# A change to a kernel

A Trainium2 kernel in raw Bass. Each change is traced through the code before it is run; then its result is given, and at the end why.

## The inputs

The reference program's inputs, by name, type and shape:

~~~text
x: float32 [1250, 1024]
src: int32 [21250]
dst: int32 [21250]
edge_weight: float32 [21250]
L0_gnn_bias: float32 [1024]
L1_gnn_rms_w: float32 [1024]
L1_gnn_W_down: float32 [1024, 256]
L1_gnn_Wl: float32 [256, 256]
L1_gnn_Wr: float32 [256, 256]
L1_gnn_att: float32 [4, 64]
L1_gnn_W_up: float32 [256, 1024]
L2_gnn_W: float32 [1024, 1024]
L2_gnn_b: float32 [1024]
L3_gnn_W_self0: float32 [1024, 1024]
L3_gnn_W_neigh0: float32 [1024, 1024]
L3_gnn_b0: float32 [1024]
L3_gnn_W_self1: float32 [1024, 1024]
L3_gnn_W_neigh1: float32 [1024, 1024]
L3_gnn_b1: float32 [1024]
~~~

## The kernel

This version passes the check below. Parts that the changes do not touch are left out, as marked.

~~~python
from contextlib import ExitStack
import concourse.bass as bass
from concourse import mybir
DT = mybir.dt
F32, F32R, I32 = DT.float32, DT.float32r, DT.int32
ALU = mybir.AluOpType
ACT = mybir.ActivationFunctionType
AX = mybir.AxisListType
P = 128
NODES, EDGES = 1250, 21250
FEAT, HID, HEADS = 1024, 256, 4
HEAD_DIM = HID // HEADS
BLOCKS = -(-NODES // P)
ROWS = BLOCKS * P
KB = FEAT // P
HALF = 512
PART = P // 2
QUAD = HALF // P
PAIR = 2 * P
SUB = 55
SUBS = -(-NODES // SUB)
SUB_TILES = 8
WINDOW = SUB_TILES * P
GROUP = 32
ROW_GROUPS = 6
FINE = 8
ROW_FINES = GROUP // FINE * ROW_GROUPS
ROW_EDGES = GROUP * ROW_GROUPS
ROUNDS = -(-P * ROW_EDGES // WINDOW)
EDGES_HELD = (ROUNDS + 1) * WINDOW + P * ROW_EDGES
CELL = 11
CELL_VIEW = 2 * P
CELL_COLS = CELL * BLOCKS
BATCH = 4
BATCHES = -(-NODES // (CELL * BATCH))
CELLS = BATCH * BATCHES
WEIGHT_BATCHES = -(-FEAT // (CELL * BATCH))
CELL_ROUNDS = -(-P * ROW_EDGES // CELL_VIEW)
FIELDS = 3
KH = HID // P
QUADS = SUB_TILES // QUAD
FAR_EDGE = 32768.0
NO_NODE = 4 * ROWS
EPS = 1e-5
RMS_EPS = 1e-6
SLOPE = 0.2
BOUND = 40.0
BIG_ROOT = 2.0 ** 50
class Memory:
    def __init__(self, nc, ctx, stage):
        self.nc, self.ctx, self.stage, self.named, self.gathered = nc, ctx, stage, [], []
    def sb(self, name, shape, dtype=F32, side=None):
        return self.ctx.enter_context(self.nc.sbuf_tensor(f"{self.stage}_{name}", shape, dtype, side=side))
    def ps(self, name, shape):
        return self.ctx.enter_context(self.nc.psum_tensor(f"{self.stage}_{name}", shape, F32))
    def sem(self, name):
        self.named.append(self.ctx.enter_context(self.nc.semaphore(f"{self.stage}_{name}")))
        return self.named[-1]
    def sems(self, name, n=2):
        return [self.sem(f"{name}{i}") for i in range(n)]
    def block(self, gpsimd_works=False):
        self.ctx.callback(self.clear)
        return self.ctx.enter_context(self.nc.Block(no_gpsimd_drain=not gpsimd_works))
    def clear(self):
        numbers = sorted(sem.num for sem in self.named)
        ends = [n for n in numbers if n + 1 not in numbers]
        if self.gathered:
            low = min(sem.num for sem in self.gathered)
            self.nc.gpsimd.dma_reset(range(low, low + len(self.gathered)))
        for first, last in zip([n for n in numbers if n - 1 not in numbers], ends):
            self.nc.gpsimd.sem_clear(range(first, last + 1))
        self.nc.all_engine_barrier(sem_only=True)
def setup(nc, io, g, edge_fields):
    with ExitStack() as ctx:
        m = Memory(nc, ctx, "setup")
        iota_i = m.sb("iota_i", [P, ROWS], I32)
        row_i = m.sb("row_i", [P, 1], I32)
        node_i = m.sb("node_i", [P, SUBS], I32)
        start_i = m.sb("start_i", [P, ROW_FINES], I32)
        row = m.sb("row", [P, 1])
        lower = m.sb("lower", [P, 1])
        held_row = m.sb("held_row", [P, 2])
        att = m.sb("att", [P, KH])
        dst_held = m.sb("dst_held", [P, ROW_FINES, FINE], I32)
        spans = m.sb("spans", [P, 2, ROW_GROUPS])
        starts = m.sb("starts", [P, 2, ROW_GROUPS])
        fine_spans = m.sb("fine_spans", [P, 2, ROW_FINES])
        fine_starts = m.sb("fine_starts", [P, 2, ROW_FINES])
        cell_nodes = m.sb("cell_nodes", [P, 2, CELLS])
        cell_hit = m.sb("cell_hit", [P, 2, CELLS, ROW_GROUPS])
        sub_nodes = m.sb("sub_nodes", [P, 2, SUBS])
        sub_hit = m.sb("sub_hit", [P, 2, SUBS, ROW_FINES])
        found = [m.sb(f"found{n}", [P, P]) for n in range(3)]
        most = [m.sb(f"most{n}", [P, 1]) for n in range(3)]
        cell_first = m.sb("cell_first", [P, 1])
        cell_span = m.sb("cell_span", [P, 1])
        edge_limits = m.sb("edge_limits", [1, 2 * SUBS])
        rounds = m.sb("rounds", [1, 2])
        found_t = [m.ps(f"found_t{n}", [P, P]) for n in range(3)]
        most_t = [m.ps(f"most_t{n}", [1, P]) for n in range(2)]
        ranges_loaded, att_loaded, made, ident_step = (
            m.sem(n) for n in "ranges_loaded att_loaded made ident_step".split())
        found_ready, found_turned, most_ready, most_turned = (
            m.sem(n) for n in "found_ready found_turned most_ready most_turned".split())
        one_ready, row_made, fields_landed = m.sem("one_ready"), m.sem("row_made"), m.sem("fields_landed")
        m.gathered = [fields_landed]
        block = m.block(gpsimd_works=True)
        @block.sync
        def _(sp):
            sp.dma_start(dst_held[:, :, :].rearrange("p g n -> p (g n)"), io["dst_by_row"])\
                .then_inc(ranges_loaded, 16)
            sp.dma_start(att[:, :], io["att_cols"]).then_inc(att_loaded, 16)
        @block.gpsimd
        def _(pool):
            pool.iota(iota_i[:, :], pattern=[[1, ROWS]], base=0, channel_multiplier=0).then_inc(made, 1)
            pool.iota(row_i[:, :], pattern=[[0, 1]], base=0, channel_multiplier=1).then_inc(made, 1)
            pool.iota(node_i[:, :], pattern=[[SUB, SUBS]], base=0, channel_multiplier=1).then_inc(made, 1)
            pool.iota(start_i[:, :], pattern=[[FINE, ROW_FINES]], base=0, channel_multiplier=ROW_EDGES)\
                .then_inc(made, 1)
            pool.memset(g["ident"][:, :], 0.0).then_inc(ident_step, 1)
            pool.wait_ge(ident_step, 1)
            pool.affine_select(out=g["ident"][:, :], in_=g["ident"][:, :], compare_op=ALU.not_equal,
                               fill=1.0, base=0, pattern=[[-1, P]], channel_multiplier=1).then_inc(made, 1)
            pool.wait_ge(row_made, 1)
            gather_fields(nc, g, edge_fields, fields_landed)
            pool.wait_ge(fields_landed, 16)
        @block.scalar
        def _(act):
            act.wait_ge(one_ready, 1)
            for part in range(2):
                nc.scalar.activation(g["counts_t"][:, part * BLOCKS // 2:(part + 1) * BLOCKS // 2, :],
                                     g["one"][:, :].unsqueeze(2).to_broadcast([P, BLOCKS // 2, ROWS]), ACT.Copy,
                                     scale=0.0)
            for part in range(2):
                clear_weights(nc, g, part)
        @block.vector
        def _(dve):
            nc.vector.memset(g["one"][:, :], 1.0).then_inc(one_ready, 1)
            nc.vector.memset(g["eps"][:, :], EPS)
            nc.vector.memset(g["rms_eps"][:, :], RMS_EPS)
            nc.vector.memset(g["att_rows"][:, :, :], 0.0)
            for n in range(3):
                nc.vector.memset(found[n][:, :], 0.0)
            dve.wait_ge(made, 5)
            nc.vector.tensor_copy(g["iota"][:, :], iota_i[:, :])
            nc.vector.tensor_copy(row[:, :], row_i[:, :])
            nc.vector.tensor_copy(fine_starts[:, 0, :], start_i[:, :])
            nc.vector.tensor_copy(starts[:, 0, :],
                                  start_i[:, :].rearrange("p (r f) -> p r f", f=GROUP // FINE)[:, :, 0])
            nc.vector.tensor_copy(cell_nodes[:, 0, :],
# ... lines 151 to 257 left out
def gather_fields(nc, g, edge_fields, landed):
    nc.gpsimd.indirect_dma_start(g["fields"][:, :, :].rearrange("g e f -> g (e f)"), None,
                                 edge_fields.rearrange("(r n) f -> r (n f)", n=GROUP),
                                 bass.IndirectOffsetOnAxis(g["cell_row"][0:CELLS, :], 0)).then_inc(landed, 16)
def clear_weights(nc, g, part):
    span = slice(part * WEIGHT_BATCHES // 2, (part + 1) * WEIGHT_BATCHES // 2)
    return nc.scalar.activation(g["weights_held"][0:CELL_COLS, span, :],
                                g["one"][0:CELL_COLS, :].unsqueeze(2)
                                .to_broadcast([CELL_COLS, WEIGHT_BATCHES // 2, BATCH * P]), ACT.Copy, scale=0.0)
def load_table(nc, g, function):
    nc.scalar.activation(g["table_loaded"][:, :], g["one"][:, :], function)
def build_graph(nc, g, edge_fields, wt_d, w_hi, w_lo, xt_first, xt_d):
    COUNT_LAG, FILL = 1, 8
# ... lines 271 to 312 left out
            def load_weights(k):
                sp.dma_start(w_lo[:, k, :].bitcast(F32), wt_d[k * P:(k + 1) * P, 0:FEAT]).then_inc(raw_ready[k], 16)
# ... lines 315 to 366 left out
            def add_counts(b):
                nodes = slice(b * BATCH * CELL, (b + 1) * BATCH * CELL)
                held = g["counts_t"][:, :, nodes]
                dve.wait_ge(counted, b + 1)
                nc.vector.tensor_tensor(held, count_ps[b % 2][:, :].rearrange("p (n a) -> p a n", a=BLOCKS),
                                        held.bitcast(F32), ALU.add).then_inc(added, 1)
            def add_weights(b):
                held = g["weights_held"][0:CELL_COLS, b, :]
                dve.wait_ge(cells_done, b + 1)
                nc.vector.tensor_tensor(held, weight_ps[b % 2][:, :], held, ALU.add).then_inc(weight_out, 1)
# ... lines 377 to 410 left out
            def split_weights(k):
                act.wait_ge(raw_ready[k], 16)
                nc.scalar.activation(w_hi[:, k, :], w_lo[:, k, :].bitcast(F32), ACT.Copy)
# ... lines 414 to 417 left out
                    if high_at[k] == b:
                        split_weights(k)
            act.wait_ge(rooted, 1)
            nc.scalar.activation(g["root"][:, :], g["degree"][:, :], ACT.Sqrt, bias=g["one"][:, :])\
                .then_inc(rooted, 1)
        @block.tensor
        def _(pe):
            for n, (held, made) in enumerate(((key, key_made), (part, part_made))):
                pe.wait_ge(made, 1)
                for t in range(2):
                    nc.tensor.transpose(turn_ps[0][:, (2 * n + t) * CELLS:(2 * n + t + 1) * CELLS],
                                        held[:, t * P:(t + 1) * P], g["ident"][0:CELLS, 0:CELLS])\
                        .then_inc(fields_turned, 1)
            for t in range(2):
                nc.tensor.transpose(turn_ps[1][:, t * CELLS:(t + 1) * CELLS], weight[:, t * P:(t + 1) * P],
                                    g["ident"][0:CELLS, 0:CELLS]).then_inc(weight_turned, 1)
            def add_cells(b):
                s = b % 2
                pe.wait_ge(src_ready, b + 1)
                pe.wait_ge(key_ready, b + 1)
                if b >= 2:
                    pe.wait_ge(added, b - 1)
                for c in range(BATCH):
                    for t in range(2):
                        last = nc.tensor.matmul(count_ps[s][:, c * CELL_COLS:(c + 1) * CELL_COLS],
                                                src_hot[s][:, 2 * c + t, :], key_hot[s][:, 2 * c + t, :],
                                                start=(t == 0), stop=(t == 1))
                last.then_inc(counted, 1)
                if b < WEIGHT_BATCHES:
                    pe.wait_ge(weighted_ready, b + 1)
                    if b >= 2:
                        pe.wait_ge(weight_out, b - 1)
                    for c in range(BATCH):
                        for t in range(2):
                            last = nc.tensor.matmul(weight_ps[s][:, c * P:(c + 1) * P],
                                                    key_hot[s][:, 2 * c + t, :].bitcast(F32),
                                                    src_weight[s][:, 2 * c + t, :], start=(t == 0), stop=(t == 1))
                    last.then_inc(cells_done, 1)
                else:
                    pe.wait_ge(counted, b + 1)
                    pe.sem_inc(cells_done, 1)
            def add_degrees(j):
                pe.wait_ge(added, whole_at[j])
                for a in range(BLOCKS):
                    last = nc.tensor.matmul(degree_ps[:, j, :], g["counts_t"][:, a, j * P:(j + 1) * P], ones[:, :],
                                            start=(a == 0), stop=(a == BLOCKS - 1))
                last.then_inc(degrees_summed, 1)
            def fill(n):
                for _ in range(n):
                    nc.tensor.matmul(turn_ps[1][:, 0:PAIR], picked(g, 0, 2), picked(g, 0, 4), start=True, stop=True)
            pe.wait_ge(weight_kept, 1)
            for b in range(BATCHES + 1):
                if b < BATCHES:
                    add_cells(b)
                if WEIGHT_BATCHES <= b < BATCHES:
                    fill(FILL)
                for j in range(BLOCKS):
                    if whole_at[j] + COUNT_LAG + 1 == b:
                        add_degrees(j)
            for j in range(BLOCKS):
                if whole_at[j] + COUNT_LAG + 1 > BATCHES:
                    add_degrees(j)
            fill(2 * FILL)
def picked(g, first, end):
    return g["pick"][:, first:end, :].rearrange("p x n -> p (x n)")
def rows(dram, tile):
    return dram[bass.ds(tile * P, P), :]
class WeightSplit:
    def __init__(self, m, name, dram, width, blocks=KB, scale=None):
        self.dram, self.width, self.blocks, self.scale = dram, width, blocks, scale
        self.slots = blocks
        self.hi = m.sb(f"{name}_hi", [P, blocks, width], F32R)
        self.lo = m.sb(f"{name}_lo", [P, blocks, width], F32R)
        self.raw = m.sb(f"{name}_raw", [P, self.slots, width])
        self.raw_ready = m.sems(f"{name}_raw_ready", self.slots)
        self.raw_free = m.sem(f"{name}_raw_free")
        self.hi_ready = m.sem(f"{name}_hi_ready")
    def load(self, sp):
        for k in range(self.blocks):
            if k >= self.slots:
                sp.wait_ge(self.raw_free, k - self.slots + 1)
            sp.dma_start(self.raw[:, k % self.slots, :], self.dram[k * P:(k + 1) * P, :])\
                .then_inc(self.raw_ready[k % self.slots], 16)
    def high(self, act, nc, blocks=None):
        for k in blocks or range(self.blocks):
            act.wait_ge(self.raw_ready[k % self.slots], 16 * (k // self.slots + 1))
            scale = 1.0 if self.scale is None else self.scale[:, k:k + 1]
            nc.scalar.activation(self.hi[:, k, :], self.raw[:, k % self.slots, :], ACT.Copy, scale=scale)\
                .then_inc(self.hi_ready, 1)
    def low(self, dve, nc):
        for k in range(self.blocks):
            dve.wait_ge(self.hi_ready, k + 1)
            scale = 1.0 if self.scale is None else self.scale[:, k:k + 1]
            nc.vector.scalar_tensor_tensor(out=self.lo[:, k, :], in0=self.raw[:, k % self.slots, :], scalar=scale,
                                           in1=self.hi[:, k, :].bitcast(F32), op0=ALU.mult,
                                           op1=ALU.subtract).then_inc(self.raw_free, 1)
    def wait(self, pe, k):
        pe.wait_ge(self.raw_free, k + 1)
def product(nc, out, hi, lo, split, width=FEAT):
    step = min(width, HALF)
    for k in range(split.blocks):
        split.wait(nc.tensor, k)
        for t, (x, w) in enumerate(((hi, split.hi), (hi, split.lo), (lo, split.hi))):
            for a in range(0, width, step):
                last = nc.tensor.matmul(out[:, a:a + step], x[:, k, :], w[:, k, a:a + step],
                                        start=(k == 0 and t == 0),
                                        stop=(k == split.blocks - 1 and t == 2))
    return last
class Norm:
    def __init__(self, m):
        self.stats = m.sb("ln_stats", [P, 2, 6])
        self.mean_var = m.sb("ln_mean_var", [P, 2])
        self.rstd = m.sb("ln_rstd", [P, 1])
        self.var_ready, self.std_ready = m.sem("ln_var_ready"), m.sem("ln_std_ready")
    def root(self, act, nc, g, n):
        act.wait_ge(self.var_ready, n)
        nc.scalar.activation(self.rstd[:, :], self.mean_var[:, 1:2], ACT.Sqrt, bias=g["eps"][:, :])\
            .then_inc(self.std_ready, 1)
    def program(self, dve, nc, out, x, n):
        for h in range(2):
            nc.vector.bn_stats(self.stats[:, h, :], x[:, h * HALF:(h + 1) * HALF])
        dve.drain()
        nc.vector.bn_aggr(self.mean_var[:, :], self.stats[:, :, :]).then_inc(self.var_ready, 1)
        dve.wait_ge(self.std_ready, n)
        nc.vector.reciprocal(self.rstd[:, :], self.rstd[:, :])
        dve.drain()
        return nc.vector.tensor_scalar(out, x, self.mean_var[:, 0:1], self.rstd[:, :], ALU.subtract,
                                       ALU.mult)
def front_stage(nc, g, io, w_hi, w_lo, xt_first, x1_d, xl_d, xr_d, loop_d, best, summed, first_src, dst_wide):
    EARLY, CLEAR, LAST_FILL = BLOCKS - 3, 4, 48
    LAST_ROW, OWN_ROWS = (BLOCKS - 1) * P, 56
    with ExitStack() as ctx:
        m = Memory(nc, ctx, "front")
        rms_w = m.sb("rms_w", [P, KB])
        w = WeightSplit(m, "down", io["L1_gnn_W_down"], HID, scale=rms_w)
        left = WeightSplit(m, "left", io["L1_gnn_Wl"], HID, blocks=KH)
        right = WeightSplit(m, "right", io["L1_gnn_Wr"], HID, blocks=KH)
        bias = m.sb("bias", [P, FEAT])
        x = m.sb("x", [P, 2, FEAT])
        y = m.sb("y", [P, 2, FEAT])
        xt_hi = [m.sb(f"xt_hi{u}", [P, KB, P], F32R) for u in range(2)]
        xt_lo = [m.sb(f"xt_lo{u}", [P, KB, P], F32R) for u in range(2)]
        xt = [xt_first, m.sb("xt1", [P, KB, P])]
        yt_hi = m.sb("yt_hi", [P, KB, P], F32R)
        yt_lo = m.sb("yt_lo", [P, KB, P], F32R)
        square = m.sb("square", [P, FEAT])
        rms = m.sb("rms", [P, 2, 2])
        down = m.sb("down", [P, HID])
        xl = m.sb("xl", [P, 2, HID])
        xr = [m.sb(f"xr_{part}", [P, 2, HID], F32R) for part in ("hi", "lo")]
        att_row = m.sb("att_row", [P, HID])
        loop_sum = m.sb("loop_sum", [P, HID])
        loop_score = m.sb("loop_score", [P, 2, HEADS])
        dt_hi = m.sb("dt_hi", [P, KH, P], F32R)
        dt_lo = m.sb("dt_lo", [P, KH, P], F32R)
        norm = Norm(m)
        y_ps = m.ps("y_ps", [P, FEAT])
        yt_ps = m.ps("yt_ps", [P, KB * P])
        down_ps = m.ps("down_ps", [P, HID])
        dt_ps = m.ps("dt_ps", [P, HID])
        xl_ps = m.ps("xl_ps", [P, HID])
        xr_ps = m.ps("xr_ps", [P, HID])
        names = "rms_ready bias_ready w_lo_ready xt_hi_ready xt_lo_ready multiplied y_ps_free bias_added normed turned " \
                "squared yt_hi_ready yt_lo_ready down_whole down_ready down_turned dt_hi_ready dt_lo_ready " \
                "xl_whole xl_ready xr_hi_ready xr_lo_ready xr_ready xr_whole att_ready best_clear first_loaded last_scored"
        s = {n: m.sem(n) for n in names.split()}
        x_ready, xt_ready, y_stored = m.sems("x_ready"), m.sems("xt_ready"), m.sems("y_stored")
        xl_stored, xr_stored = m.sems("xl_stored"), m.sems("xr_stored")
        block = m.block()
        def own_messages(engine, first, end, heads):
            for h in heads:
                own_xl = bass.AP(xl_d.tensor, first * SUB * HID + h * HEAD_DIM,
                                 [[HID, OWN_ROWS], [SUB * HID, end - first], [1, HEAD_DIM]])
                engine.dma_start(summed[0:OWN_ROWS, first:end, h, 0:HEAD_DIM], own_xl).then_inc(g["own_loaded"], 16)
        def own_scores(engine, first, end, nodes=PART):
            for t in range(2):
                scores = bass.AP(loop_d.tensor, first * SUB * HEADS + t * KH,
                                 [[HEADS, nodes], [SUB * HEADS, end - first], [1, KH]])
                engine.dma_start(best[t * PART:t * PART + nodes, first:end, :], scores)\
                    .then_inc(g["own_loaded"], 16)
        def last_scores(engine, t):
            for j in range(LAST_ROW // SUB, SUBS):
                first = max(j * SUB, LAST_ROW)
                end = min(j * SUB + PART, first + 16 * ((ROWS - first) // 16))
                engine.dma_start(best[t * PART + first - j * SUB:t * PART + end - j * SUB, j, :],
                                 loop_score[first - LAST_ROW:end - LAST_ROW, (BLOCKS - 1) % 2, t * KH:(t + 1) * KH])\
                    .then_inc(s["last_scored"], 16)
        def messages_stored(engine, tiles):
            for u in range(2):
                engine.wait_ge(xl_stored[u], 16 * ((tiles + 1 - u) // 2))
        def scores_stored(engine, tiles):
            for u in range(2):
                engine.wait_ge(xr_stored[u], 48 * ((tiles + 1 - u) // 2))
        @block.sync
        def _(sp):
            def load_turned(tile):
                u = tile % 2
                if tile >= 2:
                    sp.wait_ge(s["xt_lo_ready"], tile - 1)
                sp.dma_start(xt[u][:, :, :].rearrange("p b n -> p (b n)"), rows(io["x_t"], tile))\
                    .then_inc(xt_ready[u], 16)
            def load_plain(tile):
                u = tile % 2
                if tile >= 2:
                    sp.wait_ge(s["y_ps_free"], tile - 1)
                sp.dma_start(x[:, u, :], rows(io["x"], tile)).then_inc(x_ready[u], 16)
            def store_normed(tile):
                u = tile % 2
                sp.wait_ge(s["normed"], tile + 1)
                sp.dma_start(rows(x1_d, tile), y[:, u, :]).then_inc(y_stored[u], 16)
            def store_heads(tile):
                u = tile % 2
                sp.wait_ge(s["xl_ready"], tile + 1)
                sp.dma_start(rows(xl_d, tile), xl[:, u, :]).then_inc(xl_stored[u], 16)
                sp.wait_ge(s["xr_lo_ready"], tile + 1)
                for d, part in zip(xr_d, xr):
                    sp.dma_start(rows(d, tile), part[:, u, :].bitcast(F32)).then_inc(xr_stored[u], 16)
                sp.wait_ge(s["xr_whole"], tile + 1)
                if tile < BLOCKS - 1:
                    sp.dma_start(rows(loop_d, tile), loop_score[:, u, :]).then_inc(xr_stored[u], 16)
                else:
                    last_scores(sp, 0)
            load_turned(1)
            load_plain(0)
            sp.dma_start(bias[:, :], io["L0_gnn_bias"].partition_broadcast(P)).then_inc(s["bias_ready"], 16)
            sp.dma_start(rms_w[:, :], io["rms_cols"]).then_inc(s["rms_ready"], 16)
            w.load(sp)
            load_plain(1)
            left.load(sp)
            right.load(sp)
            sp.dma_start(att_row[:, :], io["L1_gnn_att"].partition_broadcast(P)).then_inc(s["att_ready"], 16)
            first_edge = sp.value_load(g["edge_first"][0:1, 0:1], min_val=0, max_val=P * ROW_EDGES - FINE)
            window = bass.ds(first_edge, WINDOW)
            sp.dma_start(first_src[:, :], io["src_held"][window].rearrange("(p t) -> p t", p=P))\
                .then_inc(s["first_loaded"], 16)
            sp.dma_start(dst_wide[:, :], io["dst_held"][window].partition_broadcast(P)).then_inc(s["first_loaded"], 16)
            for tile in range(BLOCKS):
                if tile + 2 < BLOCKS:
                    load_turned(tile + 2)
                    load_plain(tile + 2)
                if tile == EARLY + 2:
                    sp.wait_ge(s["best_clear"], 1)
                    messages_stored(sp, EARLY)
                    scores_stored(sp, EARLY)
                    own_messages(sp, 0, EARLY * P // SUB, range(HEADS))
                    own_scores(sp, 0, EARLY * P // SUB)
                store_normed(tile)
                if tile >= 2:
                    store_heads(tile - 2)
            for tile in range(BLOCKS - 2, BLOCKS):
                store_heads(tile)
            messages_stored(sp, BLOCKS)
            own_messages(sp, EARLY * P // SUB, SUBS, range(HEADS // 2))
            scores_stored(sp, BLOCKS - 1)
            sp.wait_ge(xr_stored[(BLOCKS - 1) % 2], 48 * (BLOCKS // 2) - 16)
            sp.wait_ge(s["last_scored"], 2 * 16 * (SUBS - LAST_ROW // SUB))
            sp.wait_ge(s["first_loaded"], 32)
            for u in range(2):
                sp.wait_ge(y_stored[u], 16 * (BLOCKS // 2))
        @block.tensor
        def _(pe):
# ... lines 679 to 704 left out
            def multiply_turned(tile):
                pe.wait_ge(s["yt_lo_ready"], tile + 1)
                pe.wait_ge(s["down_ready"], tile)
                product(nc, down_ps, yt_hi, yt_lo, w, width=HID).then_inc(s["down_whole"], 1)
            def turn_down(tile):
                pe.wait_ge(s["down_ready"], tile + 1)
                pe.wait_ge(s["dt_lo_ready"], tile)
                for k in range(KH):
                    last = nc.tensor.transpose(dt_ps[:, k * P:(k + 1) * P], down[:, k * P:(k + 1) * P],
                                               g["ident"][:, :])
                last.then_inc(s["down_turned"], 1)
            def multiply_down(tile):
                pe.wait_ge(s["dt_lo_ready"], tile + 1)
                pe.wait_ge(s["xr_ready"], tile)
                product(nc, xl_ps, dt_hi, dt_lo, left, width=HID)
                product(nc, xr_ps, dt_hi, dt_lo, right, width=HID).then_inc(s["xl_whole"], 1)
# ... lines 721 to 737 left out
        def _(act):
# ... lines 739 to 755 left out
            def take_turned(tile):
                act.wait_ge(s["turned"], tile + 1)
                if tile >= 1:
                    act.wait_ge(s["down_whole"], tile)
                nc.scalar.activation(yt_hi[:, :, :].rearrange("p b n -> p (b n)"), yt_ps[:, :], ACT.Copy)\
                    .then_inc(s["yt_hi_ready"], 1)
            def take_down(tile):
                act.wait_ge(s["down_turned"], tile + 1)
                if tile >= 1:
                    act.wait_ge(s["xl_whole"], tile)
                nc.scalar.activation(dt_hi[:, :, :].rearrange("p b n -> p (b n)"), dt_ps[:, :], ACT.Copy)\
                    .then_inc(s["dt_hi_ready"], 1)
# ... lines 768 to 772 left out
                nc.scalar.activation(xr[0][:, u, :], xr_ps[:, :], ACT.Copy).then_inc(s["xr_hi_ready"], 1)
                if tile >= 2:
                    act.wait_ge(xl_stored[u], 16 * (tile // 2))
                nc.scalar.activation(xl[:, u, :], xl_ps[:, :], ACT.Copy).then_inc(s["xl_ready"], 1)
            split_x(0)
            load_table(nc, g, ACT.Sqrt)
            split_x(1)
            for tile in range(BLOCKS + 2):
                if tile >= 2:
                    take_heads(tile - 2)
                if tile < BLOCKS:
                    norm.root(act, nc, g, tile + 1)
                    square_sum(tile)
                if tile == 0:
                    act.wait_ge(s["rms_ready"], 16)
                    for split in (w, left, right):
                        split.high(act, nc)
                if tile == 0:
                    take_turned(0)
                if tile + 2 < BLOCKS:
                    split_x(tile + 2)
                if 1 <= tile <= BLOCKS:
                    take_down(tile - 1)
                if 1 <= tile < BLOCKS:
                    take_turned(tile)
            scores_stored(act, BLOCKS - 1)
            own_scores(act, EARLY * P // SUB, LAST_ROW // SUB)
            own_scores(act, LAST_ROW // SUB, LAST_ROW // SUB + 1, LAST_ROW % SUB)
            act.wait_ge(s["xr_whole"], BLOCKS)
            last_scores(act, 1)
            messages_stored(act, BLOCKS)
            own_messages(act, EARLY * P // SUB, SUBS, range(HEADS // 2, HEADS))
        @block.vector
        def _(dve):
            def split_x(tile):
                u = tile % 2
                dve.wait_ge(s["xt_hi_ready"], tile + 1)
                if tile >= 2:
                    dve.wait_ge(s["multiplied"], tile - 1)
                nc.vector.tensor_tensor(xt_lo[u][:, :, :], xt[u][:, :, :],
                                        xt_hi[u][:, :, :].bitcast(F32), ALU.subtract).then_inc(s["xt_lo_ready"], 1)
            def add_bias(tile):
                u = tile % 2
                dve.wait_ge(x_ready[u], 16 * (tile // 2 + 1))
                nc.vector.tensor_tensor(x[:, u, :], x[:, u, :], bias[:, :], ALU.add).then_inc(s["bias_added"], 1)
            def finish(tile):
                u = tile % 2
                dve.wait_ge(s["bias_added"], tile + 1)
                if tile >= 2:
                    dve.wait_ge(y_stored[u], 16 * (tile // 2))
                    dve.wait_ge(s["squared"], tile - 1)
                    dve.wait_ge(s["turned"], tile - 1)
                dve.wait_ge(s["multiplied"], tile + 1)
                nc.vector.tensor_tensor(y[:, u, :], y_ps[:, :], x[:, u, :], ALU.add).then_inc(s["y_ps_free"], 1)
                dve.drain()
                norm.program(dve, nc, y[:, u, :], y[:, u, :], tile + 1).then_inc(s["normed"], 1)
            def scale_down(tile):
                u = tile % 2
                dve.wait_ge(s["squared"], tile + 1)
                nc.vector.reciprocal(rms[:, u, 1:2], rms[:, u, 1:2])
                dve.drain()
                dve.wait_ge(s["down_whole"], tile + 1)
                if tile >= 1:
                    dve.wait_ge(s["down_turned"], tile)
                nc.vector.tensor_scalar(down[:, :], down_ps[:, :], rms[:, u, 1:2], None, ALU.mult)\
                    .then_inc(s["down_ready"], 1)
            def take_turned(tile):
                dve.wait_ge(s["yt_hi_ready"], tile + 1)
                nc.vector.tensor_tensor(yt_lo[:, :, :].rearrange("p b n -> p (b n)"), yt_ps[:, :],
                                        yt_hi[:, :, :].rearrange("p b n -> p (b n)").bitcast(F32),
                                        ALU.subtract).then_inc(s["yt_lo_ready"], 1)
            def take_down(tile):
                dve.wait_ge(s["dt_hi_ready"], tile + 1)
                nc.vector.tensor_tensor(dt_lo[:, :, :].rearrange("p b n -> p (b n)"), dt_ps[:, :],
                                        dt_hi[:, :, :].rearrange("p b n -> p (b n)").bitcast(F32),
                                        ALU.subtract).then_inc(s["dt_lo_ready"], 1)
            def take_heads(tile):
                u = tile % 2
                dve.wait_ge(s["xr_hi_ready"], tile + 1)
                nc.vector.tensor_tensor(xr[1][:, u, :], xr_ps[:, :], xr[0][:, u, :].bitcast(F32), ALU.subtract)\
                    .then_inc(s["xr_lo_ready"], 1)
                dve.wait_ge(s["xl_ready"], tile + 1)
                nc.vector.tensor_tensor(loop_sum[:, :], xr_ps[:, :], xl[:, u, :], ALU.add)\
                    .then_inc(s["xr_ready"], 1)
                dve.drain()
                nc.vector.scalar_tensor_tensor(out=loop_sum[:, :], in0=loop_sum[:, :], scalar=SLOPE,
                                               in1=loop_sum[:, :], op0=ALU.mult, op1=ALU.max)
                dve.drain()
                nc.vector.tensor_tensor(loop_sum[:, :], loop_sum[:, :], att_row[:, :], ALU.mult)
                dve.drain()
                nc.vector.tensor_reduce(loop_score[:, u, :].rearrange("p (t k) -> p k t", t=2),
                                        loop_sum[:, :].rearrange("p (k t d) -> p k t d", k=KH, t=2),
                                        AX.X, ALU.add).then_inc(s["xr_whole"], 1)
            split_x(0)
            for k in range(KB):
                nc.vector.tensor_tensor(w_lo[:, k, :], w_lo[:, k, :].bitcast(F32), w_hi[:, k, :].bitcast(F32),
                                        ALU.subtract).then_inc(s["w_lo_ready"], 1)
            split_x(1)
            dve.wait_ge(s["bias_ready"], 16)
            add_bias(0)
            for tile in range(BLOCKS + 2):
                if tile < BLOCKS:
                    finish(tile)
                if tile == BLOCKS - 1:
                    scale_down(tile - 1)
                if tile >= 2:
                    take_heads(tile - 2)
                if 1 <= tile <= BLOCKS and tile != BLOCKS - 1:
                    scale_down(tile - 1)
                if tile == 0:
                    for split in (w, left, right):
                        split.low(dve, nc)
                    dve.wait_ge(s["att_ready"], 16)
                    add_bias(1)
                    take_turned(0)
                if tile + 2 < BLOCKS:
                    split_x(tile + 2)
                    add_bias(tile + 2)
                if 1 <= tile <= BLOCKS:
                    take_down(tile - 1)
                if 1 <= tile < BLOCKS:
                    take_turned(tile)
                if tile == CLEAR:
                    nc.vector.memset(best[:, :, :], 0.0)
                    nc.vector.memset(summed[:, :, :, :], 1.0).then_inc(s["best_clear"], 1)
def attention_stage(nc, g, src_d, dst_d, xl_d, xr_d, best, summed, x1_d, mixed_d, fetched, first_src, dst_wide):
    UNITS = QUADS * KH
    LAST = SUBS * UNITS
    FIRST_FILL, LAST_FILL = 32, 24
    RAWS = len(fetched.raw)
    FETCH_VISITS, SPLIT_VISITS = (4, 4, 5, 5, 6, 9, 12, 15, 18, 21), (5, 9, 12, 15, 18)
    AHEAD_VISIT, AHEAD_NEEDS = 17, -(-len(fetched.mixed) * P // SUB)
    rounds = nc.values_load(g["rounds"][0:1, 1:2], min_val=1, max_val=ROUNDS)
    with nc.Fori(0, rounds) as again, ExitStack() as ctx:
        m = Memory(nc, ctx, "attention")
        def slots(name, shape, dtype=F32, n=2):
            return [m.sb(f"{name}{s}", shape, dtype) for s in range(n)]
        src = [first_src] + slots("src", [P, SUB_TILES], I32)
        dst = slots("dst", [P, SUB_TILES], I32, 3)
        xr = slots("xr", [P, HID], F32R, 3)
        got = slots("got", [P, SUB_TILES, HID], F32, 3)
        hot_t = slots("hot_t", [P, WINDOW], F32R, 3)
        scaled = slots("scaled", [P, HALF])
        bent = slots("bent", [P, HALF], F32, 3)
        far = slots("far", [P, WINDOW], F32, 3)
        score_rows = m.sb("score_rows", [P, HALF], F32R)
        apart = slots("apart", [P, HALF], F32, UNITS)
        unit_max = slots("unit_max", [P, QUADS, KH])
        new_best = slots("new_best", [P, KH], F32R)
        fall = slots("fall", [P, KH])
        shift = slots("shift", [P, P + 2 * HEADS], F32R)
        shifted_rows = m.sb("shifted_rows", [P, HALF])
        clamped = m.sb("clamped", [P, QUAD, QUADS * HEADS])
        keep = slots("keep", [SUB, HEADS])
        hot = slots("hot", [P, SUB_TILES + 1, SUB])
        weighted = slots("weighted", [P, SUB_TILES, HEADS, HEAD_DIM + 1])
        inverse = m.sb("inverse", [SUB, HEADS])
        mixed = slots("mixed", [SUB, HID])
        nothing = m.sb("nothing", [ROWS - SUB * SUBS, HEAD_DIM])
        message_ps = [m.ps(f"message_ps{s}", [P, HALF]) for s in range(2)]
        spread_ps = [m.ps(f"spread_ps{s}", [P, HALF]) for s in range(2)]
        row_ps = [m.ps(f"row_ps{s}", [P, HALF]) for s in range(2)]
        mix_ps = [m.ps(f"mix_ps{s}", [P, HALF]) for s in range(2)]
        cleared, nothing_made, nothing_stored = (m.sem(n) for n in "cleared nothing_made nothing_stored".split())
        src_ready, dst_ready, xr_ready, raw_ready = (
            m.sems(f"{n}_ready", k) for n, k in (("src", 3), ("dst", 3), ("xr", 3), ("raw", RAWS)))
        dst_wide_ready, w_high_ready, w_low_ready, next_loaded, ahead_loaded = (
            m.sem(n) for n in "dst_wide_ready w_high_ready w_low_ready next_loaded ahead_loaded".split())
        got_ready = [m.sems(f"got_ready{s}_", QUADS) for s in range(3)]
        m.gathered = [sem for slot in got_ready for sem in slot]
        hot_t_ready, message_ready, scaled_ready, bent_ready, scored, rows_ready, far_ready, spread_out, maxed = (
            m.sem(n) for n in
            "hot_t_ready message_ready scaled_ready bent_ready scored rows_ready far_ready spread_out maxed".split())
        fall_ready, shift_ready, shifted, shifted_out, turned, clamp_ready, exp_ready, keep_ready, hot_ready = (
            m.sem(n) for n in
            "fall_ready shift_ready shifted shifted_out turned clamp_ready exp_ready keep_ready hot_ready".split())
        weighed, mixed_in, out_ready = (m.sem(n) for n in "weighed mixed_in out_ready".split())
        mixed_stored = m.sems("mixed_stored")
        block = m.block(gpsimd_works=True)
        @block.sync
        def _(sp):
            def load(j):
                base = sp.value_load(g["edge_first"][0:1, j:j + 1], min_val=0, max_val=P * ROW_EDGES - FINE)
                edge = sp.snap(base + again * WINDOW, min_val=0, max_val=EDGES_HELD - WINDOW)
                window = bass.ds(edge, WINDOW)
                if j >= 3:
                    sp.wait_ge(got_ready[j % 3][QUADS - 1], 16 * QUAD * (j // 3))
                if j >= 1:
                    sp.dma_start(src[j % 3][:, :], src_d[window].rearrange("(p t) -> p t", p=P))\
                        .then_inc(src_ready[j % 3], 16)
                    sp.wait_ge(far_ready, j)
                    sp.dma_start(dst_wide[:, :], dst_d[window].partition_broadcast(P)).then_inc(dst_wide_ready, 16)
                if j >= 3:
                    sp.wait_ge(shifted, j - 2)
                else:
                    sp.wait_ge(cleared, j + 1)
                held = min(PART, 32 * ((ROWS - j * SUB) // 32))
                for part in range(2):
                    sp.dma_start(xr[j % 3][part * PART:part * PART + held, :].bitcast(F32),
                                 xr_d[part][j * SUB:j * SUB + held, :]).then_inc(xr_ready[j % 3], 16)
                if j >= 3:
                    sp.wait_ge(hot_ready, j - 2)
                sp.dma_start(dst[j % 3][:, :], dst_d[window].rearrange("(p t) -> p t", p=P))\
                    .then_inc(dst_ready[j % 3], 16)
            def fetch(k):
                if k >= RAWS:
                    sp.wait_ge(w_low_ready, k - RAWS + 1)
                sp.dma_start(fetched.raw[k % RAWS][:, :], fetched.rows[k]).then_inc(raw_ready[k % RAWS], 16)
            def load_next():
                base = sp.value_load(g["edge_first"][0:1, 0:1], min_val=0, max_val=P * ROW_EDGES - FINE)
                edge = sp.snap(base + again * WINDOW + WINDOW, min_val=0, max_val=EDGES_HELD - WINDOW)
                window = bass.ds(edge, WINDOW)
                last = SUBS - 1 - (SUBS - 1) % 3
                sp.wait_ge(got_ready[0][QUADS - 1], 16 * QUAD * (last // 3 + 1))
                sp.dma_start(src[0][:, :], src_d[window].rearrange("(p t) -> p t", p=P)).then_inc(next_loaded, 16)
                sp.wait_ge(far_ready, SUBS)
                sp.dma_start(dst_wide[:, :], dst_d[window].partition_broadcast(P)).then_inc(next_loaded, 16)
            def load_ahead():
                for t, tile in enumerate(fetched.x):
                    sp.dma_start(tile[:, :], rows(x1_d, t)).then_inc(ahead_loaded, 16)
                for b in range(2):
                    sp.wait_ge(mixed_stored[b], 16 * ((AHEAD_NEEDS + 1 - b) // 2))
                for t, tile in enumerate(fetched.mixed):
                    sp.dma_start(tile[:, :], rows(mixed_d, t)).then_inc(ahead_loaded, 16)
            def store(j):
                sp.wait_ge(out_ready, j + 1)
                sp.dma_start(mixed_d[j * SUB:(j + 1) * SUB, :], mixed[j % 2][:, :])\
                    .then_inc(mixed_stored[j % 2], 16)
            load(0)
            load(1)
            load(2)
            sp.wait_ge(nothing_made, 1)
            for h in range(HEADS):
                sp.dma_start(mixed_d[SUB * SUBS:ROWS, h * HEAD_DIM:(h + 1) * HEAD_DIM], nothing[:, :])\
                    .then_inc(nothing_stored, 16)
            load(3)
            for j in range(4, SUBS):
                load(j)
                store(j - 4)
                for k, visit in enumerate(FETCH_VISITS):
                    if j == visit:
                        fetch(k)
                if j == AHEAD_VISIT:
                    load_ahead()
            load_next()
            for j in range(SUBS - 4, SUBS):
                store(j)
            sp.wait_ge(next_loaded, 32)
            sp.wait_ge(nothing_stored, 16 * HEADS)
            sp.wait_ge(ahead_loaded, 16 * (len(fetched.x) + len(fetched.mixed)))
            for r in range(RAWS):
                sp.wait_ge(raw_ready[r], 16 * (len(fetched.rows) // RAWS))
            for s in range(2):
                sp.wait_ge(mixed_stored[s], 16 * ((SUBS + 1 - s) // 2))
        @block.gpsimd
        def _(pool):
            for j in range(SUBS):
                s = j % 3
                if j >= 1:
                    pool.wait_ge(src_ready[s], 16 * (j // 3 + (1 if s else 0)))
                for t in range(SUB_TILES):
# ... lines 1034 to 1077 left out
            def take_shift(j):
                pe.wait_ge(shift_ready, j + 1)
                for a in range(QUADS):
                    last = nc.tensor.matmul(row_ps[j % 2][:, :], shift[j % 2][:, (1 - a) * HEADS:(1 - a) * HEADS + P],
                                            hot_t[j % 3][:, a * HALF:(a + 1) * HALF], start=False,
                                            stop=(a == QUADS - 1), skip_group_check=True)
                last.then_inc(shifted, 1)
            def turn(j):
                pe.wait_ge(shifted_out, j + 1)
                for t in range(QUAD):
                    last = nc.tensor.matmul(row_ps[j % 2][:, t * P:(t + 1) * P], shifted_rows[:, t * P:(t + 1) * P],
                                            g["ident"][:, :], is_transpose=True, start=(t == 0),
                                            stop=(t == QUAD - 1), skip_group_check=True)
                last.then_inc(turned, 1)
# ... lines 1092 to 1103 left out
            def fill(n):
                for _ in range(n):
                    nc.tensor.matmul(mix_ps[1][:, 0:PAIR], picked(g, 0, 2), picked(g, 0, 4), start=True, stop=True)
# ... lines 1107 to 1136 left out
        def _(act):
# ... lines 1138 to 1152 left out
            def scale(i):
                act.wait_ge(message_ready, i + 1)
                if i >= 2:
                    act.wait_ge(bent_ready, i - 1)
                nc.scalar.activation(scaled[i % 2][:, :], message_ps[i % 2][:, :], ACT.Copy, scale=SLOPE)\
                    .then_inc(scaled_ready, 1)
            def take_rows(j):
                act.wait_ge(scored, (j + 1) * UNITS)
                if j >= 1:
                    act.wait_ge(spread_out, j * UNITS)
                nc.scalar.activation(score_rows[:, :], row_ps[j % 2][:, :], ACT.Copy).then_inc(rows_ready, 1)
# ... lines 1164 to 1172 left out
            def take_shifted(j):
                act.wait_ge(shifted, j + 1)
                if j >= 1:
                    act.wait_ge(turned, j)
                nc.scalar.activation(shifted_rows[:, :], row_ps[j % 2][:, :], ACT.Copy).then_inc(shifted_out, 1)
# ... lines 1178 to 1184 left out
            def high(k):
                act.wait_ge(raw_ready[k % RAWS], 16 * (k // RAWS + 1))
                nc.scalar.activation(fetched.hi[k], fetched.raw[k % RAWS][:, :], ACT.Copy).then_inc(w_high_ready, 1)
            find_nodes(0)
            for i in range(LAST + 2 * UNITS):
# ... lines 1190 to 1198 left out
                if q == 3 and 1 <= j <= SUBS:
                    take_shifted(j - 1)
                    keep_sums(j - 1)
                if q == 3 and j in SPLIT_VISITS:
                    high(SPLIT_VISITS.index(j))
        @block.vector
        def _(dve):
            def clear(s):
                nc.vector.memset(xr[s][:, :].bitcast(F32), 0.0).then_inc(cleared, 1)
            def bend(i):
                dve.wait_ge(scaled_ready, i + 1)
                if i >= 3:
                    dve.wait_ge(scored, i - 2)
                nc.vector.tensor_tensor(bent[i % 3][:, :], message_ps[i % 2][:, :], scaled[i % 2][:, :], ALU.max)\
                    .then_inc(bent_ready, 1)
# ... lines 1214 to 1236 left out
            def keep_best(j):
                dve.wait_ge(fall_ready, j + 1)
                nc.vector.tensor_copy(best[:, j, :], new_best[j % 2][:, :].bitcast(F32))
# ... lines 1240 to 1247 left out
            def clamp(j):
                dve.wait_ge(turned, j + 1)
                if j >= 1:
                    dve.wait_ge(exp_ready, j)
                nc.vector.tensor_scalar(clamped[:, :, :], row_ps[j % 2][:, :].rearrange("p (t r) -> p t r", r=P)
                                        [:, :, 0:QUADS * HEADS], BOUND, None, ALU.min).then_inc(clamp_ready, 1)
# ... lines 1254 to 1282 left out
            def low(k):
                dve.wait_ge(w_high_ready, k + 1)
                nc.vector.tensor_tensor(fetched.lo[k], fetched.raw[k % RAWS][:, :], fetched.hi[k].bitcast(F32),
                                        ALU.subtract).then_inc(w_low_ready, 1)
# ... lines 1287 to 1294 left out
            for i in range(LAST + 3 * UNITS):
# ... lines 1296 to 1313 left out
                if q == 3 and 3 <= j <= SUBS + 2:
                    finish(j - 3)
                if q == 0 and j - 1 in SPLIT_VISITS:
                    low(SPLIT_VISITS.index(j - 1))
class Fetched:
    def __init__(self, m, io):
# ... lines 1320 to 1329 left out
GCN, GCN_SUM, SELF, NEIGH, HIDDEN_SUM, SELF_NEXT, NEIGH_NEXT, LAST_SUM = range(8)
def layers_stage(nc, g, io, mixed_d, x1_d, x2_d, x3_d, self_d, hidden_d, out_d, fetched):
    DENSE, SUMS, TURNED = (GCN, SELF, NEIGH, SELF_NEXT, NEIGH_NEXT), (GCN_SUM, HIDDEN_SUM, LAST_SUM), (SELF, SELF_NEXT)
    PHASES, LAST = 8, BLOCKS - 1
    MIXED_SLOTS, UP_SLOTS, UP_AHEAD, MIXED_AHEAD = len(fetched.mixed), 3, 2, 3
    SPLIT, RAWS = len(fetched.w_hi), len(fetched.raw)
    WEIGHTS = {SELF: io["L3_gnn_W_self0"], NEIGH: io["L3_gnn_W_neigh0"], SELF_NEXT: io["L3_gnn_W_self1"],
               NEIGH_NEXT: io["L3_gnn_W_neigh1"]}
    STORED = {GCN: x2_d, GCN_SUM: x3_d, SELF: self_d, HIDDEN_SUM: hidden_d, SELF_NEXT: self_d, LAST_SUM: out_d}
    NORMED = (GCN, GCN_SUM, LAST_SUM)
    BIASES = {GCN_SUM: io["L2_gnn_b"], SELF: io["L3_gnn_b0"], SELF_NEXT: io["L3_gnn_b1"]}
    EVEN, ODD = range(0, BLOCKS, 2), range(1, BLOCKS, 2)
    SIDE_LOADS = ([(GCN_SUM, 0), (SELF, 0)] + [(HIDDEN_SUM, t) for t in EVEN] + [(SELF_NEXT, 0)]
                  + [(LAST_SUM, t) for t in EVEN])
    REST_LOADS = ([(GCN_SUM, t) for t in range(BLOCKS)] + [(HIDDEN_SUM, t) for t in ODD]
                  + [(SELF_NEXT, t) for t in range(BLOCKS)] + [(LAST_SUM, t) for t in ODD])
    def unit(phase, t):
        return phase * BLOCKS + t
    def output(phase, t):
        return list(STORED).index(phase) * BLOCKS + t
    def turn_number(phase, t):
        return (0 if phase == GCN else 1 + TURNED.index(phase)) * BLOCKS + t
    def sum_number(phase, t):
        return SUMS.index(phase) * BLOCKS + t
    def raw_number(phase, k):
        return KB - SPLIT + list(WEIGHTS).index(phase) * KB + k if phase in WEIGHTS else k - SPLIT
# ... lines 1356 to 1387 left out
        def up_tile(t):
            return (x[0], x[1], rest)[t % UP_SLOTS][:, :]
        def mixed_turn(t):
            return turn_ps[:, t % 2 * HALF:t % 2 * HALF + KH * P]
        def stored(engine, phase, t):
            o = output(phase, t)
            engine.wait_ge(y_stored[o % 2], 16 * (o // 2 + 1))
# ... lines 1395 to 1397 left out
            def load_mixed(t):
                sp.wait_ge(mixed_turned, t - MIXED_SLOTS + 1)
                sp.dma_start(mixed[t % MIXED_SLOTS][:, :], rows(mixed_d, t)).then_inc(mixed_ready[t % MIXED_SLOTS], 16)
            def load_up(t):
                if t >= UP_SLOTS:
                    sp.wait_ge(up_free, t - UP_SLOTS + 1)
                sp.dma_start(up_tile(t), rows(x1_d, t)).then_inc(up_ready[t % UP_SLOTS], 16)
# ... lines 1405 to 1420 left out
            def load_bias(phase):
                before = SIDE_LOADS.index((phase, 0))
                if before:
                    sp.wait_ge(side_free, before)
                sp.dma_start(side[:, :], BIASES[phase].partition_broadcast(P)).then_inc(side_ready, 16)
# ... lines 1426 to 1477 left out
            def load_raw(r, rows_in):
                pool.wait_ge(w_low_ready, r - RAWS + 1)
                pool.dma_start(raw[r % RAWS], rows_in).then_inc(raw_ready[r % RAWS], 16)
            def load_weight(phase, k):
                load_raw(raw_number(phase, k), rows(WEIGHTS[phase], k))
            def store(phase, t):
                o = output(phase, t)
                pool.wait_ge(y_ready, o + 1)
                pool.dma_start(rows(STORED[phase], t), y[o % 2][:, :]).then_inc(y_stored[o % 2], 16)
# ... lines 1487 to 1601 left out
            def fill(n):
                for _ in range(n):
                    nc.tensor.matmul(y_ps[1][:, 0:HALF], fetched.up_hi[0][:, 0:P], fetched.up_lo[0][:, 0:HALF],
                                     start=True, stop=True)
# ... lines 1606 to 1651 left out
            def take_mixed(t):
                act.wait_ge(mixed_turned, t + 1)
                if t >= 2:
                    act.wait_ge(up_multiplied, t - 1)
                nc.scalar.activation(mixed_hi[t % 2][:, :, :].rearrange("p b n -> p (b n)"), mixed_turn(t), ACT.Copy)\
                    .then_inc(mixed_high, 1)
# ... lines 1658 to 1666 left out
            def take_dense(phase, t):
                n = unit(phase, t)
                act.wait_ge(multiplied, n + 1)
                scale = g["root"][:, t:t + 1] if phase == GCN else 1.0
                nc.scalar.activation(hi[t], y_ps[n % 2][:, :], ACT.Copy, scale=scale).then_inc(dense_high, 1)
# ... lines 1672 to 1704 left out
            def weight_low(phase, k):
                r = raw_number(phase, k)
                dve.wait_ge(w_high_ready, r + 1)
                nc.vector.tensor_tensor(w_lo[k], raw[r % RAWS], w_hi[k].bitcast(F32), ALU.subtract)\
                    .then_inc(w_low_ready, 1)
            def take_mixed(t):
                dve.wait_ge(mixed_high, t + 1)
                nc.vector.tensor_tensor(mixed_lo[t % 2][:, :, :].rearrange("p b n -> p (b n)"), mixed_turn(t),
                                        mixed_hi[t % 2][:, :, :].rearrange("p b n -> p (b n)").bitcast(F32),
                                        ALU.subtract).then_inc(mixed_low, 1)
            def take_turned(phase, t):
                dve.wait_ge(turned_high, turn_number(phase, t) + 1)
                nc.vector.tensor_tensor(lo[t], turn_ps[:, :], hi[t].bitcast(F32), ALU.subtract).then_inc(turned_low, 1)
            def take_dense(phase, t):
                n = unit(phase, t)
                dve.wait_ge(dense_high, (DENSE.index(phase) // 2) * BLOCKS + t + 1)
                scale = g["root"][:, t:t + 1] if phase == GCN else 1.0
                nc.vector.scalar_tensor_tensor(out=lo[t], in0=y_ps[n % 2][:, :], scalar=scale, in1=hi[t].bitcast(F32),
                                               op0=ALU.mult, op1=ALU.subtract).then_inc(y_ps_free, 1)
            def add_loops(t):
                dve.wait_ge(counts_ready[t % 2], 16 * (t // 2 + 1))
                nc.vector.tensor_tensor(counts[t % 2][:, t, :], counts[t % 2][:, t, :].bitcast(F32), g["ident"][:, :],
                                        ALU.add).then_inc(loop_added, 1)
# ... lines 1728 to 1734 left out
            def normalise(phase, t, out):
                norm.program(dve, nc, out, out, NORMED.index(phase) * BLOCKS + t + 1).then_inc(y_ready, 1)
# ... lines 1737 to 1856 left out
def graph_layers(nc, io, out):
    def dram(name, shape):
        return nc.dram_tensor(name, shape, F32, kind="Internal").ap()
# ... lines 1860 to 1919 left out
def kernel(**inputs):
# ... lines 1921 to 1924 left out
    def pad(a, size, value):
        return np.concatenate([a, np.full(size - a.shape[0], value, a.dtype)])
    def columns(a):
        return np.ascontiguousarray(a.reshape(-1, P).T)
# ... lines 1929 to 1948 left out
    io = {n: nc.dram_tensor(f"in_{n}", a.shape, mybir.dt.from_np(a.dtype), kind="ExternalInput").ap()
          for n, a in arrays.items()}
    out = nc.dram_tensor("out", (ROWS, FEAT), F32, kind="ExternalOutput").ap()
# ... lines 1952 to 1955 left out
~~~

## The check

Each version is built for the chip and then run in the instruction-level simulator with its race detector on. The run must end, and the outputs must be finite and agree with the reference within bounds. A version can fail by a data race, a semaphore race, a deadlock, NaN or inf, wrong values, a read of memory that it has not written, or a refusal by the build. The simulator fills memory that was never written with NaN and refuses most reads of bytes that still belong to an earlier tile. The race detector takes semaphore waits and drains, with what follows from them, as order. Queue order serves between TensorE's matmuls and transposes, except in the row-tile case below; on another engine it does not order a compute instruction's write after an earlier compute instruction's read, whatever the distance. It also counts as data races, when nothing orders them, two engines on one PSUM bank and 32-partition quadrant, reads included; two matmuls from different row tiles of one tiling mode into one bank and quadrant; and two Pool instructions in which different Q7 cores both read or both write the same 16 partitions, the cores being counted from each operand's start partition. A wait on an engine's compute instruction covers its earlier compute instructions. Most reads of SBUF or PSUM bytes last written under another tensor's name are refused, padding included.

## Change 1, to the kernel above

~~~diff
--- before.py
+++ after.py
@@ -17,7 +17,7 @@
 PART = P // 2
 QUAD = HALF // P
 PAIR = 2 * P
-SUB = 55
+SUB = 60
 SUBS = -(-NODES // SUB)
 SUB_TILES = 8
 WINDOW = SUB_TILES * P
@@ -545,7 +545,7 @@
                                        ALU.mult)
 def front_stage(nc, g, io, w_hi, w_lo, xt_first, x1_d, xl_d, xr_d, loop_d, best, summed, first_src, dst_wide):
     EARLY, CLEAR, LAST_FILL = BLOCKS - 3, 4, 48
-    LAST_ROW, OWN_ROWS = (BLOCKS - 1) * P, 56
+    LAST_ROW, OWN_ROWS = (BLOCKS - 1) * P, 60
     with ExitStack() as ctx:
         m = Memory(nc, ctx, "front")
         rms_w = m.sb("rms_w", [P, KB])
@@ -900,7 +900,7 @@
     LAST = SUBS * UNITS
     FIRST_FILL, LAST_FILL = 32, 24
     RAWS = len(fetched.raw)
-    FETCH_VISITS, SPLIT_VISITS = (4, 4, 5, 5, 6, 9, 12, 15, 18, 21), (5, 9, 12, 15, 18)
+    FETCH_VISITS, SPLIT_VISITS = (4, 4, 5, 5, 6, 9, 12, 15, 18, 20), (5, 9, 12, 15, 18)
     AHEAD_VISIT, AHEAD_NEEDS = 17, -(-len(fetched.mixed) * P // SUB)
     rounds = nc.values_load(g["rounds"][0:1, 1:2], min_val=1, max_val=ROUNDS)
     with nc.Fori(0, rounds) as again, ExitStack() as ctx:
~~~

### Trace

1. The hunks.
 - `SUB` 55→60: `SUBS`, the shapes of `hot`, `keep`, `mixed`, `nothing` and the setup tiles, all node offsets `j * SUB`, and `LAST`, `AHEAD_NEEDS`.
 - `OWN_ROWS` 56→60: partitions of `summed` filled by `own_messages`.
 - `FETCH_VISITS` last entry 21→20: when `fetch(9)` is issued.

2. Derived sizes. `SUBS` = ceil(1250/60) = 21, so subs end at row 1260. `ROWS` is 1280. `nothing` has 1280 − 1260 = 20 rows, and the stores to `mixed_d[1260:1280]` fit it. Rows 0 to 1259 come from `store(j)`, so `mixed_d` is wholly written. `hot` grows from 9·55·4 = 1980 to 2160 bytes per slot, 360 bytes over two slots. `best` and `summed` have unseen allocations, but their use spans `SUBS`, which falls. Space growth is small.

3. Does `own_messages` leave bounds or read unstored rows? The early call covers subs 0 to 896//60 = 14, last row 13·60 + 60 = 840, below the 896 rows awaited by `messages_stored(sp, EARLY)`. The late call covers subs 14 to 20, last row 1200 + 60 = 1260, below 1280, after `messages_stored(..., BLOCKS)`. All 60 nodes of a sub get their own message; leaving 56 would have lost four, so the second hunk is needed. The destination is `summed[0:60]`. Its allocation is left out; 56 was already more than the old `SUB`, so it is not simply `[SUB, ...]`, and the printed lines show no bound below 60.

4. Are the self scores complete? Early: subs 0–13, 64 nodes each, last row 844 < 896. On ACT, `own_scores(act, 14, 19)` ends at 18·60 + 64 = 1144, below 1152, the end of what `loop_d` receives. The next call takes sub 19, `LAST_ROW % SUB` = 12 nodes, rows 1140–1151. `last_scores` runs j = 19, 20. For j = 19, first = 1152 and end = min(1204, 1280) = 1204: `best[12:64]` from `loop_score[0:52]`. For j = 20, first = 1200 and end = min(1264, 1280) = 1264: `loop_score[48:112]`. The partitions 0–11 and 12–63 of sub 19 are disjoint and complete. `last_scored` receives 2 DMAs on each of 2 engines, 64; SP waits 2·16·(21−19) = 64. The number of `own_loaded` DMAs stays 14.

5. `load(j)` for `xr`: at j = 20, held = min(64, 32·(80//32)) = 64, rows 1200–1263, inside 1280. For j = 0 it is 64 too.

6. Fetch order. The SP loop ends at j = 20, so visit 21 would never come; 20 is reached, and all ten fetches are issued. Could `fetch(9)` deadlock? The value of `RAWS` is set by unseen lines; five splits against ten fetches suggests 5, making the wait `w_low_ready` ≥ 5. `low(4)` runs at Vector visit 19, q = 0. SP has just passed `store(16)`, whose `finish(16)` is at visit 19, q = 3, later on the same queue. Loads through 20 are already issued, so the wait closes.

7. `load_next` with 21 subs: `last` = 20 − 20 % 3 = 18, waiting `got_ready[0][1]` ≥ 64·7. Subs 0, 3, …, 18 are seven users of slot 0, so the count is exact and no later sub reads `src[0]`. `far_ready` ≥ 21 covers `dst_wide`. The final `mixed_stored` waits are 16·11 and 16·10, matching 11 even and 10 odd stores.

8. `load_ahead` at 17 follows `store(13)`, so 14 stores are issued. `AHEAD_NEEDS` = ceil(128·n/60) is at most 14 for n up to 6. The value n is left out; the old visit also had subs 0–13 stored, with ceil(128·n/55) needed, which is never smaller. It closes.

9. Does the edge window still fit? If all 21250 edges are in the sorted list, a sub averages 60·17 = 1020 against `WINDOW` 1024, plus rounding to 8. Several subs probably overflow. The code answers with `nc.Fori(0, rounds)`, `edge = base + again * WINDOW`, `load_next` for the next window, and `best`/`summed` kept outside the loop. `EDGES_HELD` holds `ROUNDS + 1` windows past the last start. All DMA waits finish before the block ends, and `clear` then zeroes the semaphores behind a barrier. The rounds calculation and `keep_sums` are left out. What is printed supports a second round, at a cost in time only.

10. One-hot width: the 64-row halves (`PART`) still hold 60 nodes. The message matmul output likely touches no new PSUM quadrant.

11. Weighing: no certain fault is met. The riskiest new element is a second round; `edge = sp.snap(base + again * WINDOW, ...)` with `load_next` closes it as far as printed. The riskiest new access is the sub 19/20 split of scores, closed by `end = min(j * SUB + PART, ...)` and the matching 64 count. The forecast is a pass.

Verdict before the run: it passes the check (chance of passing: 77 in 100).

### Result

The version passed the check.

## Why change 1 passed

A near version deadlocked:

~~~text
DeadlockException: Deadlock detected!
simulate(): machine quiescent with 5 timeline(s) still parked — deadlock:
  Core 0: SP waits for an instruction of its own.
  The program has branches, so an instruction said to be still to come may never run.
  Core 0: SP is stuck at I-4348 (EventSemaphore): attention_raw_ready4 (Sem213) is 16 and must be >= 32. SP I-3959 (DMACopy, kernel.py:980) adds 16 on each pass of its loop, and SP is stuck in that loop at I-4348.
[cut]
~~~

From that version to this one:

~~~diff
--- before.py
+++ after.py
@@ -901,5 +901,5 @@
     FIRST_FILL, LAST_FILL = 32, 24
     RAWS = len(fetched.raw)
-    FETCH_VISITS, SPLIT_VISITS = (4, 4, 5, 5, 6, 9, 12, 15, 18, 21), (5, 9, 12, 15, 18)
+    FETCH_VISITS, SPLIT_VISITS = (4, 4, 5, 5, 6, 9, 12, 15, 18, 20), (5, 9, 12, 15, 18)
     AHEAD_VISIT, AHEAD_NEEDS = 17, -(-len(fetched.mixed) * P // SUB)
     rounds = nc.values_load(g["rounds"][0:1, 1:2], min_val=1, max_val=ROUNDS)
~~~

The easiest place to break was the fetch schedule. With `SUB = 60`, `SUBS` = ceil(1250/60) = 21, so `for j in range(4, SUBS)` in the SP program ends at j = 20. A fetch is issued only under `if j == visit: fetch(k)`. A last visit of 21 is then never reached, `fetch(9)` is never issued, and one increment of 16 is missing.

The near version shows this. SP waits at `sp.wait_ge(raw_ready[r], 16 * (len(fetched.rows) // RAWS))`; the message gives `attention_raw_ready4` at 16 with 32 needed. Slot 4 with five slots takes k = 4 and k = 9. The value of `RAWS` is not printed, but the message's slot 4, its 32 and ten visits fit five. "SP waits for an instruction of its own" says that the missing increment was SP's own to issue; the DMA that the message names, I-3959, is the one that gave the 16.

The entry 20 restores `fetch(9)`. In the starting kernel `SUBS` = ceil(1250/55) = 23, so j reached 22 and visit 21 was met.

The rule comes from the code and the message: every increment that a final wait counts and that is issued under `if j == visit` must be issued on a visit that the loop reaches. The other `SUB` offsets also hold: `last_scores` runs for subs 19 and 20, two DMAs on each of two engines, 64 against the wait of 2·16·2.

On a chip. No chip run of this version is shown, and a pass in the simulator leaves that open.

The trace in hindsight. Step 6 decided it: "visit 21 would never come; 20 is reached". Its reading of `RAWS` as 5 was inferred from five splits against ten fetches, since the line that sets the length of `fetched.raw` is left out; the near version's slot 4 at 16 of 32 agrees.

The recounts hold: 21 subs, 20 rows of `nothing`, sub 19 split at 12 nodes, `last_scored` 64, `got_ready` 64·7 from seven users of slot 0, final stores 11 and 10.

Step 3 (size of `summed`), step 8 (count of `fetched.mixed`) and step 9 (rounds) rested on left-out lines, and step 6's place of `finish(16)` on a partly printed loop; the pass settles these for this simulator run. Whether a second round ran is not shown, so that part of step 9 stays open. Step 10's "message matmul output", if `message_ps` is meant, is read over all 128 partitions.

To carry over. When a constant that shortens a loop changes, check that every hand-listed visit number still falls inside the loop, and that each final semaphore wait counts only increments actually issued.
